# A change to a kernel

A Trainium2 kernel in raw Bass. Each change is traced through the code before it is run; then its result is given, and at the end why.

## The inputs

From the reference program:

~~~python
kernel_name = 'mk_sandwich_d1_jaxref_r8_128839'
_drawn_inputs = setup_inputs
def setup_inputs(seed: int=0):
    np.random.seed(seed)
    _w = jnp.asarray
    def _L0_attn_setup():
        import jax, jax.numpy as jnp
        import numpy as np
        INFTY_APPROX = 1e+30
        ROTARY_BASE = 10000.0
        ATTN_SCALE = 1.0 / 128.0
        def rope(x):
            T, D = (x.shape[-2], x.shape[-1])
            half = D // 2
            pos = jnp.arange(T, dtype=jnp.float32)[:, None]
            freqs = jnp.power(ROTARY_BASE, -jnp.arange(half, dtype=jnp.float32) / half)[None, :]
            rad = pos * freqs
            cos = jnp.cos(rad).astype(x.dtype)
            sin = jnp.sin(rad).astype(x.dtype)
            even, odd = jnp.split(x, 2, axis=-1)
            r_even = even * cos - odd * sin
            r_odd = even * sin + odd * cos
            return jnp.concatenate([r_even, r_odd], axis=-1)
        key = jax.random.key(seed)
        ks = jax.random.split(key, 5)
        B, T, M, H, D = (2, 256, 256, 16, 128)
        stddev = M ** (-0.5)
        return {'x': jax.random.normal(ks[0], (B, T, M), dtype=jnp.float32), 'wq': stddev * jax.random.normal(ks[1], (M, H, D), dtype=jnp.float32), 'wk': stddev * jax.random.normal(ks[2], (M, H, D), dtype=jnp.float32), 'wv': stddev * jax.random.normal(ks[3], (M, H, D), dtype=jnp.float32), 'wo': stddev * jax.random.normal(ks[4], (H, D, M), dtype=jnp.float32)}
    _L0_attn_in = _L0_attn_setup()
    def _L0_ffn_setup():
        import jax, jax.numpy as jnp
        import numpy as np
        ALPHA = 1.702
        LIMIT = 7.0
        TOP_K = 4
        B, S, H = (1, 128, 256)
        E, D = (16, 256)
        key = jax.random.key(seed)
        ks = jax.random.split(key, 7)
        s = 0.02
        return {'hidden_states': jax.random.normal(ks[0], (B, S, H), dtype=jnp.float32), 'router_weight': jax.random.normal(ks[1], (E, H), dtype=jnp.float32) * s, 'router_bias': jax.random.normal(ks[2], (E,), dtype=jnp.float32) * s, 'gate_up_proj': jax.random.normal(ks[3], (E, H, 2 * D), dtype=jnp.float32) * s, 'gate_up_proj_bias': jax.random.normal(ks[4], (E, 2 * D), dtype=jnp.float32) * s, 'down_proj': jax.random.normal(ks[5], (E, D, H), dtype=jnp.float32) * s, 'down_proj_bias': jax.random.normal(ks[6], (E, H), dtype=jnp.float32) * s}
    _L0_ffn_in = _L0_ffn_setup()
    _d = {'L0_attn_x': _L0_attn_in['x'], 'L0_attn_wq': _L0_attn_in['wq'], 'L0_attn_wk': _L0_attn_in['wk'], 'L0_attn_wv': _L0_attn_in['wv'], 'L0_attn_wo': _L0_attn_in['wo'], 'L0_ffn_router_weight': _L0_ffn_in['router_weight'], 'L0_ffn_router_bias': _L0_ffn_in['router_bias'], 'L0_ffn_gate_up_proj': _L0_ffn_in['gate_up_proj'], 'L0_ffn_gate_up_proj_bias': _L0_ffn_in['gate_up_proj_bias'], 'L0_ffn_down_proj': _L0_ffn_in['down_proj'], 'L0_ffn_down_proj_bias': _L0_ffn_in['down_proj_bias']}
    _x0 = _d['L0_attn_x']
    _d['L0_attn_x'] = jax.random.normal(jax.random.fold_in(jax.random.key(seed), 1), (4, 256, 256), dtype=_x0.dtype)
    del _x0
    return _d
def setup_inputs(seed=0):
    import zlib
    import numpy as np
    out = dict(_drawn_inputs(seed))
    spreads = {}
    factors = {}
    for name, (base, spread) in spreads.items():
        noise = np.random.default_rng([zlib.crc32(name.encode()), seed]).standard_normal(out[name].shape)
        drawn = base * np.exp(spread * noise) if base else spread * noise
        out[name] = jnp.asarray(drawn.astype(out[name].dtype))
    for name, factor in factors.items():
        out[name] = (out[name] * factor).astype(out[name].dtype)
    return out
~~~

## The kernel

This version passes the check below. Parts that the changes do not touch are left out, as marked.

~~~python
from contextlib import ExitStack
import numpy as np
import concourse.bass as bass
from concourse import mybir
F32 = mybir.dt.float32
F32R = mybir.dt.float32r
I32 = mybir.dt.int32
U32 = mybir.dt.uint32
ALU = mybir.AluOpType
ACT = mybir.ActivationFunctionType
AX_X = mybir.AxisListType.X
P = 128
B, T, M = 4, 256, 256
H, D = 16, 128
E, DF, TOP = 16, 256, 4
N = B * T
KM = M // P
TILES = N // P
SLOTS = B * H
LEAD = 4
# ... lines 21 to 26 left out
EARLY = ((N - T) * TOP - E * (P - 1) + P - 1) // P
# ... lines 28 to 35 left out
def block_kernel(nc, x_d, wq_d, wk_d, wv_d, wo_d, rw_d, rb_d, gu_d, gub_d, dn_d, dnb_d,
                 rope_cos_d, rope_sin_d, mask_d, ident_d, out_d):
    ctx = ExitStack()
    with ctx:
# ... lines 40 to 44 left out
        def part(name, shape, dt=F32):
            return scopes[-1].enter_context(nc.sbuf_tensor(name, shape, dt))
        x = sb("x", [P, TILES, M])
        xrow = sb("xrow", [P, TILES, ROW])
        xn = xrow[:, :, 0:M]
# ... lines 50 to 63 left out
        rwT = sb("rwT", [P, KM, E])
        rb = sb("rb", [P, E])
        blank = sb("blank", [P, ROW])
        before = sb("before", [P, P])
# ... lines 68 to 91 left out
        scopes.append(ExitStack())
        qk_h = part("qk_h", [P, H, 2, KM, D], F32R)
        qk_l = part("qk_l", [P, H, 2, KM, D], F32R)
        wv_h = part("wv_h", [P, H // 2, KM, 2 * D], F32R)
        wv_l = part("wv_l", [P, H // 2, KM, 2 * D], F32R)
        scopes.pop().close()
# ... lines 98 to 105 stand in the diff
        qkT = part("qkT", [P, QR, 2, T])
        score = part("score", [P, 2, P + T])
        row_bias = part("row_bias", [P, 2, 2])
        row_sum = part("row_sum", [P, 2, 2])
        row_rec = part("row_rec", [P, 2, 2])
# ... lines 111 to 116 stand in the diff
        wo_h = part("wo_h", [P, H, M], F32R)
        wo_l = part("wo_l", [P, H, M], F32R)
        scopes.append(ExitStack())
        raw_qk = [part(f"raw_qk{a}", [P, 2, KM, D]) for a in range(RAW)]
        raw_v = part("raw_v", [P, KM, 2 * D])
        raw_o = [part(f"raw_o{a}", [P, M]) for a in range(2)]
        scopes.pop().close()
        xT = part("xT", [P, KM, T])
# ... lines 125 to 139 left out
        xgT = sb("xgT", [P, XT, KM, P])
        gu_now = sb("gu_now", [P, 2, KM, 2, DF])
# ... lines 142 to 150 left out
        late_h = sb("late_h", [P, LATE, M], F32R)
        late_l = sb("late_l", [P, LATE, M], F32R)
        late_token = sb("late_token", [P, LATE, 2], I32)
        token = sb("token", [P, LATE])
        from_end = sb("from_end", [P, LATE, TILES])
        rows_d = nc.dram_tensor("rows_d", (BLANK + P, ROW), F32).ap()
# ... lines 157 to 163 stand in the diff
        ps_rank = [ps_spare[r + 1][:, 2 * E:4 * E] for r in range(B - 1)] + [bank[6][:, 0:2 * E]]
        ps_moeT = ps_spare[1:] + [bank[6]]
        ps_routeT = ps_spare[1:] + [bank[7]]
        ps_start = ps_spare[1:] + [bank[7]]
        ps_early_count = ps_spare[B - 1][:, 4 * E:5 * E]
        ps_early_table = ps_spare[B - 1]
        ps_count = bank[6][:, 2 * E:3 * E]
        ps_table = bank[6]
        ps_x = bank[0:2]
        ps_gu = bank[2:4]
        ps_y = bank[4:6]
        ps_out = [ps_y[i % 2] for i in range(TILE_MAX - 1)] + [ps_gu[TILE_MAX % 2]]
        ps_sum = bank[6:8] + bank[0:2]
# ... lines 177 to 204 left out
        pool_sin = sem("pool_sin")
# ... lines 206 to 217 left out
        act_pT = sem("act_pT")
        act_v = sem("act_v")
        act_oT = sem("act_oT")
# ... lines 221 to 234 left out
        dve_rope = sem("dve_rope")
        dve_max = sem("dve_max")
# ... lines 237 to 251 left out
        dve_table = sem("dve_table")
        dve_early_over = sem("dve_early_over")
        dve_early_plan = sem("dve_early_plan")
        dve_early_table = sem("dve_early_table")
# ... lines 256 to 263 left out
        pe_s = sem("pe_s")
        pe_pT = sem("pe_pT")
        pe_oT = sem("pe_oT")
        pe_v = sem("pe_v")
# ... lines 268 to 308 left out
        def entry(i, column):
            t, j = (early_table, i) if i < EARLY else (table, i - EARLY)
# ... lines 311 to 313 left out
        def _(sp):
# ... lines 315 to 335 left out
            def load_dn(e):
                sp.dma_start(dn_w[:, e, :, :], dn_rows[e]).then_inc(dma_dn, 16)
# ... lines 338 to 342 left out
            for h in range(RAW, H):
# ... lines 344 to 363 left out
            v_split(sp, H // 2 - 2)
            load_v(H // 2 - 1)
            for h in range(H - 4, H):
                sp.wait_ge(pool_o, h - 1)
                load_o(h)
            for j in range(H - 7, E * REGION // P // FILL_STEP):
# ... lines 370 to 376 left out
            for j in range(H // 2):
                sp.wait_ge(pe_qk, SLOTS - H + 2 * j + 2)
                load_gu(j)
                load_gu(E // 2 + j)
                if j == H // 2 - 1:
                    break
                sp.wait_ge(pe_v, (SLOTS - H) // 2 + j + 1)
                load_dn(j)
                load_dn(E // 2 + j)
            start_sum(2)
            def load_rows(i):
                row = sp.value_load(entry(i, 1), min_val=0, max_val=BLANK)
                if i >= XG:
                    sp.wait_ge(dma_sum[HOME[i - XG]], added(i - XG))
# ... lines 391 to 404 stand in the diff
            sp.wait_ge(dma_scatter, 16 * TILES * TOP)
            for i in range(EARLY, EARLY + 3):
                load_rows(i)
            start_sum(3)
            for i in range(EARLY + 3, EARLY + XG):
                load_rows(i)
# ... lines 411 to 413 left out
            for i in range(EARLY + XG, TILE_MAX):
                load_rows(i)
# ... lines 416 to 429 left out
        def _(pool):
# ... lines 431 to 448 left out
            def times_sine(n):
                pool.wait_ge(act_swap, n + 1)
                v = by_sin[:, n % 2, :].rearrange("p (b t) -> p b t", b=2)
                pool.tensor_tensor(v, v, rope_sin[:, :].unsqueeze(1).broadcast_to([P, 2, T]), ALU.mult).then_inc(pool_sin, 1)
# ... lines 453 to 459 left out
            def tables(part):
# ... lines 461 to 475 left out
                else:
                    pool.wait_ge(pool_table, 8)
                    pool.iota(xrow[:, :, TOKEN:TOKEN + 1].bitcast(I32), [[P, TILES], [0, 1]], base=0, channel_multiplier=1).then_inc(pool_table, 1)
                    pool.tensor_scalar(before[:, :], mask[:, P:T], 0.0, None, ALU.is_lt).then_inc(pool_table, 1)
                    pool.tensor_scalar(up_to[:, :, :], up_to[:, :, :], 0.0, None, ALU.is_ge).then_inc(pool_table, 1)
                    pool.memset(tile_edge[:, 0:1], -1.0).then_inc(pool_table, 1)
            power("x", 0)
# ... lines 483 to 490 stand in the diff
            low_qk(5)
            times_sine(3)
            low_o(0)
            pool.memset(blank[:, :], 0.0).then_inc(pool_blank, 1)
            pool.wait_ge(pool_blank, 1)
            pool.iota(blank[:, TOKEN:TOKEN + 1].bitcast(I32), [[0, 1]], base=N, channel_multiplier=1).then_inc(pool_blank, 1)
            for n in range(SLOTS):
                b, h = n // H, n % H
                if b == 0 and h >= 1 and h + 5 < H:
                    low_qk(h + 5)
                if n + LEAD < SLOTS:
                    times_sine(n + LEAD)
                if b == 0:
                    if h + 1 < H:
                        low_o(h + 1)
                    if h % 2 == 1 and h // 2 + 2 < H // 2:
# ... lines 507 to 554 left out
            for i in range(2, EARLY):
                add_rows(i)
            pool.wait_ge(dma_start, 16 * B)
            for i in range(EARLY, LAST):
# ... lines 559 to 562 left out
        def _(sc):
            def copy(out, in_):
                return sc.activation(out, in_, ACT.Copy)
            def high_qk(h):
                sc.wait_ge(dma_qk[h % RAW], 32 * (h // RAW) + 32)
                copy(qk_h[:, h, :, :, :], raw_qk[h % RAW][:, :, :, :]).then_inc(act_qk, 1)
            def high_v(g):
                sc.wait_ge(dma_v, 16 * g + 16)
                copy(wv_h[:, g, :, :], raw_v[:, :, :]).then_inc(act_wv, 1)
            def swap(n):
                sc.wait_ge(pe_qk, n + 1)
                if n >= 2:
                    sc.wait_ge(dve_rope, n - 1)
                copy(by_sin[0:64, n % 2, :], ps_qk[n % 2][64:128, :])
                copy(by_sin[64:128, n % 2, :], ps_qk[n % 2][0:64, :]).then_inc(act_swap, 1)
            def softmax_exp(n):
                sc.wait_ge(dve_max, n + 1)
                if n >= 2:
                    sc.wait_ge(pe_pT, n - 1)
                for i, (lo, hi) in enumerate([(0, P), (P, P + T)]):
                    e = sc.activation(prob[:, n % 2, lo:hi], score[:, n % 2, lo:hi], ACT.Exp,
                                      bias=row_bias[:, n % 2, i:i + 1], scale=-1.0,
                                      accum_out=row_sum[:, n % 2, i:i + 1])
                e.then_inc(act_exp, 1)
            def values(m):
                sc.wait_ge(pe_v, m + 1)
                if m >= 2:
                    sc.wait_ge(pe_oT, 2 * m - 2)
                copy(V[:, m % 2, :, :], ps_v[:, :].rearrange("p (s c) -> p s c", s=2)).then_inc(act_v, 1)
            def oT_high(n):
# ... lines 593 to 602 stand in the diff
                for i in range(2):
                    m = sc.activation(out[:, 2 * u + i, :], src[:, 2 * u + i, :], ACT.Identity,
                                      bias=shift[:, 2 * n + i:2 * n + i + 1], scale=rstd[:, 2 * n + i:2 * n + i + 1])
                    if each_tile is not None:
                        m.then_inc(each_tile, 1)
                if each_tile is None:
                    m.then_inc(act_norm, 1)
# ... lines 610 to 615 left out
            def xT_high(b):
                sc.wait_ge(pe_xT, b + 1)
                if b >= 2:
                    sc.wait_ge(pe_qk, H * (b - 1))
                    sc.wait_ge(pe_v, H // 2 * (b - 1))
                copy(xT_h[:, b % 2, :, :], ps_spare[b - 1][:, :].rearrange("p (k t) -> p k t", k=KM)).then_inc(act_xT, 1)
            def moeT_out(r):
                sc.wait_ge(pe_moeT, r + 1)
                if r:
                    sc.wait_ge(pe_logits, r)
                copy(xT[:, :, :], ps_moeT[r][:, :].rearrange("p (k t) -> p k t", k=KM)).then_inc(act_moeT, 1)
# ... lines 627 to 631 left out
            def routeT_out(r):
                sc.wait_ge(pe_routeT, r + 1)
                if r:
                    sc.wait_ge(pe_start, r)
                copy(routeT[:, :], ps_routeT[r][0:E, 0:2 * P]).then_inc(act_routeT, 1)
            def start_out(r):
# ... lines 638 to 640 left out
                copy(started[:, :, :], ps_start[r][:, :].rearrange("p (s m) -> p s m", s=2)).then_inc(act_start, 1)
            def load_table(function, c):
                sc.wait_ge(dma_ident, 16)
                sc.activation(idle[:, c:c + 1], ident[:, 0:1], function)
            def xgT_out(i):
                sc.wait_ge(pe_xgT, i + 1)
                if i >= XT:
                    sc.wait_ge(pe_gu, i - XT + 1)
                copy(xgT[:, i % XT, :, :], ps_x[i % 2][:, 0:KM * P].rearrange("p (k t) -> p k t", k=KM)).then_inc(act_xgT, 1)
            def gelu(i):
                sc.wait_ge(dve_gate, i + 1)
                if i >= 2:
                    sc.wait_ge(dve_act, i - 1)
                sc.activation(glu[:, i % 2, :, :], gate[:, i % 2, :, :], ACT.Gelu_apprx_sigmoid).then_inc(act_glu, 1)
            def place_gu(i):
                e = sc.value_load(entry(i, 0), min_val=0, max_val=E - 1)
                if i >= 2:
                    sc.wait_ge(pe_gu, i - 1)
                copy(gu_now[:, i % 2, 1, :, :], gu_w[:, bass.ds(e, 1), 1, :].rearrange("p o (d s) -> p (o s) d", s=2)).then_inc(act_gu, 1)
                return e
            def weigh(i, e):
                sc.wait_ge(pe_y, i + 1)
                if i >= LAST:
                    sc.activation(late_h[:, i - LAST, :], ps_out[i][:, 0:M], ACT.Copy,
                                  scale=xg[:, i % XG, bass.ds(e + M, 1)]).then_inc(act_y, 1)
                    return
                if i >= YR:
                    sc.wait_ge(dma_sum[HOME[i - YR]], added(i - YR))
                sc.activation(y[:, i % YR, :], ps_out[i][:, 0:M], ACT.Copy,
                              scale=xg[:, i % XG, bass.ds(e + M, 1)]).then_inc(act_y, 1)
            sc.dma_start(ident[:, :], ident_d).then_inc(dma_ident, 16)
# ... lines 672 to 682 stand in the diff
            high_qk(3)
            swap(1)
            values(0)
            high_v(1)
            swap(2)
            high_qk(4)
            swap(3)
# ... lines 690 to 696 stand in the diff
                if n + LEAD < SLOTS:
                    swap(n + LEAD)
                probT_out(n)
                if b == 0:
                    if h + 6 < H:
                        high_qk(h + 6)
                    if h % 2 == 0 and h // 2 + 2 < H // 2:
                        high_v(h // 2 + 2)
                    if h in (4, 5, 6):
                        normalise("x", h - 3, xn, x)
                if b < B - 1 and h == 9:
                    xT_high(b + 1)
                if b >= 1:
                    if h == 3:
                        normalise("b", b - 1, xn, x)
                    if h == 5:
                        if b == 1:
                            qk_split(sc, H - 1)
                            v_split(sc, H // 2 - 1)
                            sc.wait_ge(pool_o, H)
                        moeT_out(b - 1)
                    if h == 6:
                        expo_out(b - 1)
                    if h == (12 if b < B - 1 else 10):
                        routeT_out(b - 1)
                    if h == (13 if b < B - 1 else 11):
# ... lines 723 to 773 stand in the diff
                    xgT_out(i + 1)
                if i < TILE_MAX:
                    gelu(i)
                if i > EARLY:
                    weigh(i - 2, experts[i - 2])
                if EARLY + 4 <= i < EARLY + 8:
                    shift_x(i - EARLY - 4)
# ... lines 781 to 792 left out
        def _(dve):
# ... lines 794 to 812 left out
            def xT_low(b, ps):
                dve.wait_ge(act_xT, b + 1)
                dve.tensor_tensor(xT_l[:, b % 2, :, :], ps[:, :].rearrange("p (k t) -> p k t", k=KM),
                                  xT_h[:, b % 2, :, :].bitcast(F32), ALU.subtract).then_inc(dve_xT, 1)
            def cosine(n):
                dve.wait_ge(act_swap, n + 1)
                v = ps_qk[n % 2][:, :].rearrange("p (b t) -> p b t", b=2)
                dve.tensor_tensor(v, v, rope_cos[:, :].unsqueeze(1).broadcast_to([P, 2, T]), ALU.mult).then_inc(dve_cos, 1)
            def rotate(n):
                dve.wait_ge(pool_sin, n + 1)
                dve.wait_ge(dve_cos, n + 1)
                if n >= QR:
                    dve.wait_ge(pe_s, n - QR + 1)
                dve.tensor_tensor(qkT[:, n % QR, :, :].rearrange("p w t -> p (w t)"), ps_qk[n % 2][:, :], by_sin[:, n % 2, :],
                                  ALU.add).then_inc(dve_rope, 1)
            def row_max(n):
                dve.wait_ge(pe_s, n + 1)
                if n >= 2:
                    dve.wait_ge(act_exp, n - 1)
                dve.memset(row_sum[:, n % 2, :], 0.0)
                for i, (lo, hi) in enumerate([(0, P), (P, P + T)]):
                    m = dve.tensor_tensor_reduce(score[:, n % 2, lo:hi], ps_s[:, lo:hi], mask[:, P:T] if i == 0 else mask[:, :],
                                                 -1.0 / D, FILL, ALU.add, ALU.min, row_bias[:, n % 2, i:i + 1])
                m.then_inc(dve_max, 1)
            def normalise_prob(n):
                dve.wait_ge(act_exp, n + 1)
                dve.reciprocal(row_rec[:, n % 2, :], row_sum[:, n % 2, :]).then_inc(dve_rec, 1)
                dve.wait_ge(dve_rec, n + 1)
                for i, (lo, hi) in enumerate([(0, P), (P, P + T)]):
                    m = dve.tensor_scalar(prob[:, n % 2, lo:hi], prob[:, n % 2, lo:hi], row_rec[:, n % 2, i:i + 1],
                                          None, ALU.mult)
# ... lines 844 to 850 stand in the diff
                row_stats(ps_r[r % 2][:, :].rearrange("p (s m) -> p s m", s=2), "a", r, 0)
            def residual(r):
                n = NORMS.index(("a", r))
                dve.wait_ge(pool_rstd, n + 1)
                for i in range(2):
                    m = dve.scalar_tensor_tensor(out=x[:, 2 * r + i, :], in0=ps_r[r % 2][:, i * M:(i + 1) * M],
                                                 scalar=rstd[:, 2 * n + i:2 * n + i + 1], in1=x[:, 2 * r + i, :],
                                                 op0=ALU.mult, op1=ALU.add)
                m.then_inc(dve_taken, 1)
                dve.wait_ge(dve_taken, r + 1)
                row_stats(x, "b", r)
            def small_tables():
# ... lines 863 to 866 left out
                dve.tensor_copy(rwT[:, :, :], small[:, 4 * E:6 * E].rearrange("p (k e) -> p k e", k=KM)).then_inc(dve_small, 1)
# ... lines 868 to 929 left out
            def leave_out_early():
                chain(dve.tensor_scalar(before_end[:, :], before_end[:, :], float(EARLY), 0.0, ALU.add, ALU.max))
# ... lines 932 to 938 left out
            def early_table_out():
                dve.wait_ge(pe_early_table, 1)
                dve.tensor_copy(early_table[0:1, 0:2 * P], ps_early_table[0:1, 0:2 * P]).then_inc(dve_early_table, 1)
# ... lines 942 to 958 left out
            def table_out():
                dve.wait_ge(pe_table, 1)
                dve.tensor_copy(table[0:1, 0:2 * P], ps_table[0:1, 0:2 * P]).then_inc(dve_table, 1)
# ... lines 962 to 971 left out
            def place_gu(i):
                e = dve.value_load(entry(i, 0), min_val=0, max_val=E - 1)
                if i >= 2:
                    dve.wait_ge(pe_gu, i - 1)
                dve.tensor_copy(gu_now[:, i % 2, 0, :, :],
                                gu_w[:, bass.ds(e, 1), 0, :].rearrange("p o (d s) -> p (o s) d", s=2)).then_inc(dve_gu, 1)
                return e
            def clamp(i, e):
# ... lines 980 to 992 left out
            def gated(i):
                dve.wait_ge(act_glu, i + 1)
                dve.wait_ge(dve_up, i + 1)
                if i >= AR:
                    dve.wait_ge(pe_y, i - AR + 1)
                dve.scalar_tensor_tensor(out=act[:, i % AR, :, :], in0=up[:, i % 2, :, :], scalar=1.0 + LIMIT,
                                         in1=glu[:, i % 2, :, :], op0=ALU.min, op1=ALU.mult).then_inc(dve_act, 1)
            dve.memset(qkT[:, 0, :, :], 0.0).then_inc(dve_idle, 1)
            dve.wait_ge(dma_x[0], 16)
            row_stats(x, "x", 0)
            low_qk(0)
            xT_low(0, ps_s)
            low_qk(1)
# ... lines 1006 to 1015 stand in the diff
            rotate(2)
            cosine(3)
# ... lines 1018 to 1024 stand in the diff
                if n + 1 < SLOTS:
                    normalise_prob(n + 1)
                if b == 0:
                    if h + 1 < H:
                        high_o(h + 1)
# ... lines 1030 to 1034 left out
                if b >= 1:
                    if h == 1:
                        attn_stats(b - 1)
                    if h == 2:
                        residual(b - 1)
# ... lines 1040 to 1042 left out
                        share(b - 1)
                        place(b - 1)
                if b == B - 1:
                    if h == 8:
                        count_early()
                    if h == 9:
# ... lines 1049 to 1056 stand in the diff
                    row_max(n + 2)
# ... lines 1058 to 1084 stand in the diff
            plan_tiles()
            clamp(5, experts[5])
            gated(5)
            experts[7] = place_gu(7)
            table_out()
            clamp(6, experts[6])
            gated(6)
# ... lines 1092 to 1101 stand in the diff
                dve.wait_ge(dve_token, 1)
                dve.tensor_tensor(from_end[:, :, :], full_edge[:, :].unsqueeze(1).broadcast_to([P, LATE, TILES]),
                                  token[:, :].unsqueeze(2).broadcast_to([P, LATE, TILES]), ALU.subtract).then_inc(dve_token, 1)
                dve.wait_ge(dve_token, 2)
            def which_token(j, u):
                tiles = slice(2 * u, 2 * u + 2)
# ... lines 1108 to 1114 left out
            for i in range(EARLY, TILE_MAX):
                if i + 1 < TILE_MAX:
                    experts[i + 1] = place_gu(i + 1)
                clamp(i, experts[i])
                gated(i)
                if i == EARLY + 10:
                    token_rows()
                if EARLY + 10 < i <= EARLY + 10 + 4 * LATE:
                    which_token((i - EARLY - 11) // 4, (i - EARLY - 11) % 4)
                if i - 2 >= LAST:
                    late_low(i - 2 - LAST, experts[i - 2])
            for j in range(LATE - 2, LATE):
                late_low(j, experts[LAST + j])
# ... lines 1128 to 1150 left out
        def _(pe):
# ... lines 1152 to 1157 left out
            def qk_chunk(n):
                b, h = n // H, n % H
# ... lines 1160 to 1163 left out
                if n >= 2:
                    pe.wait_ge(dve_rope, n - 1)
                for w in range(2):
                    m = product(ps_qk[n % 2][:, w * T:(w + 1) * T],
                                [(qk_h[:, h, w, k, :], qk_l[:, h, w, k, :], xT_h[:, b % 2, k, :], xT_l[:, b % 2, k, :])
                                 for k in range(KM)])
                m.then_inc(pe_qk, 1)
            def v_half(m, s):
                b, g = m // (H // 2), m % (H // 2)
# ... lines 1173 to 1180 left out
                v = product(ps_v[:, s * T:(s + 1) * T], [(xT_h[:, b % 2, k, cols], xT_l[:, b % 2, k, cols], wv_h[:, g, k, :], wv_l[:, g, k, :])
                                                         for k in range(KM)])
                if s == 1:
                    v.then_inc(pe_v, 1)
            def scores(n):
                pe.wait_ge(dve_rope, n + 1)
                if n:
                    pe.wait_ge(dve_max, n)
                pe.matmul(ps_s[:, 0:P], qkT[:, n % QR, 0, 0:P], qkT[:, n % QR, 1, 0:P], start=True, stop=True)
                pe.matmul(ps_s[:, P:P + T], qkT[:, n % QR, 0, P:T], qkT[:, n % QR, 1, :],
                          start=True, stop=True).then_inc(pe_s, 1)
            def turn_prob(n):
                pe.wait_ge(dve_norm, n + 1)
                if n:
                    pe.wait_ge(act_pT, n)
                for i in range(3):
                    m = pe.transpose(ps_pT[:, i * P:(i + 1) * P], prob[:, n % 2, i * P:(i + 1) * P], ident[:, :])
                m.then_inc(pe_pT, 1)
            def weigh_values(n):
# ... lines 1200 to 1210 stand in the diff
                pe.wait_ge(dve_oT, n + 1)
                if b == 0:
                    pe.wait_ge(pool_o, h + 1)
                if b == 1 and h == 0:
                    pe.wait_ge(dve_xT, 2)
                if b >= 2 and h == 0:
                    pe.wait_ge(act_start, b - 1)
                for s in range(2):
                    m = product(ps_r[b % 2][:, s * M:(s + 1) * M],
                                [(oT_h[:, n % 2, s * P:(s + 1) * P], oT_l[:, n % 2, s * P:(s + 1) * P], wo_h[:, h, :], wo_l[:, h, :])],
                                first=(h == 0 and s == 0), last=(h == H - 1))
                m.then_inc(pe_r, 1)
            def turn_rows(u, ps):
                for s in range(2):
                    for k in range(KM):
                        m = pe.transpose(ps[:, k * T + s * P:k * T + (s + 1) * P], xn[:, 2 * u + s, k * P:(k + 1) * P], ident[:, :])
# ... lines 1227 to 1234 left out
            def turn_moe(r):
                pe.wait_ge(act_norm, APPLIED.index(("b", r)) + 1)
                pe.wait_ge(dve_taken, r + 1)
                turn_rows(r, ps_moeT[r]).then_inc(pe_moeT, 1)
            def small_tables():
# ... lines 1240 to 1244 left out
                for k in range(KM):
                    m = pe.transpose(small[:, (4 + k) * E:(5 + k) * E], rw[:, k * P:(k + 1) * P], ident[0:E, 0:E])
                m.then_inc(pe_small, 1)
            def router_logits(r):
                pe.wait_ge(act_moeT, r + 1)
                pe.wait_ge(dve_small, 1)
                if r == B - 1:
                    pe.wait_ge(dve_taken, B)
                for t in range(2):
                    for k in range(KM):
                        m = pe.matmul(ps_logits[r][:, t * E:(t + 1) * E], xT[:, k, t * P:(t + 1) * P], rwT[:, k, :],
                                      start=(k == 0), stop=(k == KM - 1))
                m.then_inc(pe_logits, 1)
            def ranks(r):
                tiles = slice(2 * r, 2 * r + 2)
                pe.wait_ge(pool_table, 12)
                pe.wait_ge(dve_earlier, r + 1)
                pe.matmul(ps_rank[r], before[:, :], chosen[:, tiles, :].rearrange("p t e -> p (t e)"), start=True, stop=False)
                pe.matmul(ps_rank[r], ones[:, :], earlier[:, tiles, :].rearrange("p t e -> p (t e)"),
                          start=False, stop=True).then_inc(pe_rank, 1)
# ... lines 1265 to 1273 left out
            def counts():
                pe.wait_ge(dve_earlier, B)
                pe.matmul(ps_count, ones[:, :], earlier[:, TILES, :], start=True, stop=True).then_inc(pe_count, 1)
            def turn_route(r):
# ... lines 1278 to 1294 left out
            def keep_busy(lhs, rhs, count, out=bank[4]):
# ... lines 1296 to 1302 left out
            def turn_tile(i):
                pe.wait_ge(dma_xg[i % XG], 16 * (i // XG + 1))
                if i >= 2:
                    pe.wait_ge(act_xgT, i - 1)
                for k in range(KM):
                    m = pe.transpose(ps_x[i % 2][:, k * P:(k + 1) * P], xg[:, i % XG, k * P:(k + 1) * P], ident[:, :])
                m.then_inc(pe_xgT, 1)
            def gate_up(i):
# ... lines 1311 to 1315 left out
                for s in range(2):
                    for r in range(2):
                        for k in range(KM):
                            m = pe.matmul(ps_gu[i % 2][:, (2 * s + r) * P:(2 * s + r + 1) * P],
                                          gu_now[:, i % 2, k, s, r * P:(r + 1) * P],
                                          xgT[:, i % XT, k, :], start=(k == 0), stop=(k == KM - 1))
# ... lines 1322 to 1340 left out
            turn_rows(0, ps_s).then_inc(pe_xT, 1)
            qk_chunk(0)
            qk_chunk(1)
            v_half(0, 0)
            v_half(0, 1)
            qk_chunk(2)
# ... lines 1347 to 1369 stand in the diff
                    small_tables()
                if b >= 1:
                    if h == 4:
                        turn_moe(b - 1)
                    if h == 5:
                        router_logits(b - 1)
                    if h == 6:
                        if b == B - 1:
                            early_counts()
                        ranks(b - 1)
                if b == B - 1 and h == 12:
                    early_plan()
                if b < B - 1 and h == 8:
                    turn_x(b + 1)
                if b >= 1:
                    if h == (11 if b < B - 1 else 9):
                        turn_route(b - 1)
# ... lines 1387 to 1413 stand in the diff
            turn_tile(7)
            gate_up(6)
            table_rows()
            down(5)
            start_sums(B - 1)
            turn_tile(8)
            gate_up(7)
            down(6)
            gate_up(8)
            down(7)
            pe.wait_ge(dve_table, 1)
            turn_tile(EARLY)
            for i in range(EARLY, TILE_MAX + 2):
                if i + 1 < TILE_MAX:
                    turn_tile(i + 1)
                if i < TILE_MAX:
                    gate_up(i)
                if i > EARLY:
# ... lines 1432 to 1456 left out
def _tables():
    half = D // 2
    freqs = np.power(np.float32(10000.0), -np.arange(half, dtype=np.float32) / np.float32(half)).astype(np.float32)
    rad = (freqs[:, None] * np.arange(T, dtype=np.float32)[None, :]).astype(np.float32)
    cos, sin = np.cos(rad).astype(np.float32), np.sin(rad).astype(np.float32)
    mask = np.zeros((P, T), np.float32)
# ... lines 1463 to 1469 left out
def kernel(**inputs):
# ... lines 1471 to 1478 left out
    args.append(nc.dram_tensor("out_0_dram", (B, T, M), F32, kind="ExternalOutput").ap())
# ... lines 1480 to 1482 left out
~~~

## The check

Each version is built for the chip and then run in the instruction-level simulator with its race detector on. The run must end, and the outputs must be finite and agree with the reference within bounds. A version can fail by a data race, a semaphore race, a deadlock, NaN or inf, wrong values, a read of memory that it has not written, or a refusal by the build. The simulator fills memory that was never written with NaN and refuses most reads of bytes that still belong to an earlier tile.

## Change 1, to the kernel above

~~~diff
--- before.py
+++ after.py
@@ -98,8 +98,8 @@
         gu_w = sb("gu_w", [P, E, KM, 2 * DF])
         dn_w = sb("dn_w", [P, E, 2, M])
         scopes.append(ExitStack())
-        xT_h = part("xT_h", [P, 2, KM, T], F32R)
-        xT_l = part("xT_l", [P, 2, KM, T], F32R)
+        xT_parts = part("xT_parts", [P, 2, 2, KM, T], F32R)
+        xT_h, xT_l = xT_parts[:, :, 0, :, :], xT_parts[:, :, 1, :, :]
         rope_cos = part("rope_cos", [P, T])
         rope_sin = part("rope_sin", [P, T])
         by_sin = part("by_sin", [P, 2, 2 * T])
@@ -111,6 +111,7 @@
         mask = part("mask", [P, T])
         prob = part("prob", [P, 2, P + T])
         probT = part("probT", [P, P + T])
+        turned = [probT[:, :]] * (SLOTS - 1) + [score[:, 0, :]]
         V = part("V", [P, 2, 2, 2 * D])
         oT_h = part("oT_h", [P, 2, T], F32R)
         oT_l = part("oT_l", [P, 2, T], F32R)
@@ -157,7 +158,9 @@
         sum_d = [nc.dram_tensor(f"sum{i}_d", (N + P, M), F32).ap() for i in range(SUMS)]
         bank = [ctx.enter_context(nc.psum_tensor(f"bank{i}", [P, 512], F32)) for i in range(8)]
         ps_qk = bank[0:2]
-        ps_s, ps_pT, ps_oT, ps_v = bank[2:6]
+        ps_s, ps_pT = bank[2:4]
+        ps_v = bank[5]
+        ps_oT = [bank[4]] * (SLOTS - 1) + [bank[5]]
         ps_r = bank[6:8]
         ps_spare = [bank[6 + (u + 1) % 2] for u in range(B)]
         ps_logits = [ps_spare[r + 1][:, 0:2 * E] for r in range(B - 1)] + [bank[7][:, 0:2 * E]]
@@ -391,14 +394,14 @@
                 sp.dma_start(xg[:, i % XG, :], rows_d[bass.ds(row, P), :]).then_inc(dma_xg[i % XG], 16)
             sp.wait_ge(dve_early_table, 1)
             sp.wait_ge(dma_scatter, 16 * (TILES - 2) * TOP)
+            sp.wait_ge(pe_v, (SLOTS - H) // 2)
+            for i in range(3):
+                load_rows(i)
             sp.wait_ge(pe_v, SLOTS // 2)
+            load_dn(H // 2 - 1)
+            load_dn(E - 1)
             sp.wait_ge(pool_sin, SLOTS)
             sp.wait_ge(dve_rope, SLOTS)
-            sp.wait_ge(pe_s, SLOTS)
-            for i in range(3):
-                load_rows(i)
-            load_dn(H // 2 - 1)
-            load_dn(E - 1)
             for i in range(3, EARLY):
                 load_rows(i)
             sp.wait_ge(dve_table, 1)
@@ -483,8 +486,8 @@
             low_qk(2)
             pool.wait_ge(dma_rope, 32)
             times_sine(0)
+            times_sine(1)
             low_qk(3)
-            times_sine(1)
             low_v(1)
             times_sine(2)
             low_qk(4)
@@ -593,10 +596,10 @@
                 sc.wait_ge(pe_oT, n + 1)
                 if n >= 2:
                     sc.wait_ge(pe_r, n - 1)
-                copy(oT_h[:, n % 2, :], ps_oT[:, 0:T]).then_inc(act_oT, 1)
+                copy(oT_h[:, n % 2, :], ps_oT[n][:, 0:T]).then_inc(act_oT, 1)
             def probT_out(n):
                 sc.wait_ge(pe_pT, n + 1)
-                copy(probT[:, :], ps_pT[:, 0:P + T]).then_inc(act_pT, 1)
+                copy(turned[n], ps_pT[:, 0:P + T]).then_inc(act_pT, 1)
             def normalise(kind, u, out, src, each_tile=None):
                 n = NORMS.index((kind, u))
                 sc.wait_ge(pool_shift, n + 1)
@@ -672,11 +675,11 @@
             sc.dma_start(rope_cos[:, :], rope_cos_d).then_inc(dma_rope, 16)
             sc.dma_start(rope_sin[:, :], rope_sin_d).then_inc(dma_rope, 16)
             sc.dma_start(mask[:, :], mask_d).then_inc(dma_mask, 16)
+            normalise("x", 0, xn, x)
             high_qk(0)
-            normalise("x", 0, xn, x)
-            high_qk(1)
             sc.wait_ge(pe_xT, 1)
             copy(xT_h[:, 0, :, :], ps_s[:, :].rearrange("p (k t) -> p k t", k=KM)).then_inc(act_xT, 1)
+            high_qk(1)
             high_v(0)
             high_qk(2)
             swap(0)
@@ -690,7 +693,7 @@
             high_qk(5)
             softmax_exp(0)
             softmax_exp(1)
-            for n in range(SLOTS):
+            for n in range(SLOTS - 3):
                 b, h = n // H, n % H
                 if n % 2 == 0 and n:
                     values(n // 2)
@@ -723,51 +726,58 @@
                         start_out(b - 1)
                 if n + 2 < SLOTS:
                     softmax_exp(n + 2)
-                if n + 3 == SLOTS:
-                    load_table(ACT.Gelu_apprx_sigmoid, 0)
-                if n == SLOTS - 1:
-                    sc.wait_ge(dve_early_table, 1)
-                    sc.wait_ge(dma_gu, 16 * E)
-                    xgT_out(0)
-                    experts = {0: place_gu(0)}
                 oT_high(n)
             def place_tile(i):
                 experts[i] = place_gu(i)
                 xgT_out(i)
+            probT_out(SLOTS - 3)
+            softmax_exp(SLOTS - 1)
+            oT_high(SLOTS - 3)
+            values(SLOTS // 2 - 1)
+            probT_out(SLOTS - 2)
+            sc.wait_ge(dve_early_table, 1)
+            sc.wait_ge(dma_gu, 16 * E)
+            experts = {0: place_gu(0)}
+            probT_out(SLOTS - 1)
+            oT_high(SLOTS - 2)
+            xgT_out(0)
+            oT_high(SLOTS - 1)
             place_tile(1)
+            load_table(ACT.Gelu_apprx_sigmoid, 0)
+            place_tile(2)
             gelu(0)
-            place_tile(2)
             place_tile(3)
             gelu(1)
             normalise("b", B - 1, xn, x)
+            weigh(0, experts[0])
+            moeT_out(B - 1)
             gelu(2)
-            moeT_out(B - 1)
-            weigh(0, experts[0])
             weigh(1, experts[1])
-            gelu(3)
+            place_tile(4)
             load_table(ACT.Exp, 1)
-            place_tile(4)
             expo_out(B - 1)
             load_table(ACT.Gelu_apprx_sigmoid, 2)
             weigh(2, experts[2])
             place_tile(5)
+            gelu(3)
             gelu(4)
             weigh(3, experts[3])
+            routeT_out(B - 1)
             place_tile(6)
-            routeT_out(B - 1)
             gelu(5)
             weigh(4, experts[4])
             place_tile(7)
             gelu(6)
-            place_tile(8)
             weigh(5, experts[5])
             start_out(B - 1)
+            place_tile(8)
             gelu(7)
             weigh(6, experts[6])
+            sc.wait_ge(dve_table, 1)
+            experts[EARLY] = place_gu(EARLY)
             gelu(8)
             weigh(7, experts[7])
-            sc.wait_ge(dve_table, 1)
-            place_tile(EARLY)
+            xgT_out(EARLY)
             for i in range(EARLY, TILE_MAX + 2):
                 if i + 1 < TILE_MAX:
                     experts[i + 1] = place_gu(i + 1)
@@ -844,7 +854,7 @@
                 m.then_inc(dve_norm, 1)
             def oT_low(n):
                 dve.wait_ge(act_oT, n + 1)
-                dve.tensor_tensor(oT_l[:, n % 2, :], ps_oT[:, 0:T], oT_h[:, n % 2, :].bitcast(F32),
+                dve.tensor_tensor(oT_l[:, n % 2, :], ps_oT[n][:, 0:T], oT_h[:, n % 2, :].bitcast(F32),
                                   ALU.subtract).then_inc(dve_oT, 1)
             def attn_stats(r):
                 dve.wait_ge(pe_r, H * (r + 1))
@@ -1006,10 +1016,10 @@
             low_v(0)
             dve.wait_ge(dma_rope, 32)
             cosine(0)
+            rotate(0)
+            cosine(1)
+            rotate(1)
             high_o(0)
-            cosine(1)
-            rotate(0)
-            rotate(1)
             dve.wait_ge(dma_mask, 16)
             row_max(0)
             cosine(2)
@@ -1018,7 +1028,7 @@
             row_max(1)
             normalise_prob(0)
             rotate(3)
-            for n in range(SLOTS):
+            for n in range(SLOTS - 3):
                 b, h = n // H, n % H
                 if n >= 1:
                     oT_low(n - 1)
@@ -1049,8 +1059,6 @@
                         plan_early()
                     if h == 10:
                         leave_out_early()
-                    if h == 13:
-                        early_table_out()
                 if b < B - 1 and h == 10:
                     xT_low(b + 1, ps_spare[b])
                 if n + 2 < SLOTS:
@@ -1058,27 +1066,35 @@
                 if n + LEAD < SLOTS:
                     cosine(n + LEAD)
                     rotate(n + LEAD)
+            early_table_out()
+            oT_low(SLOTS - 4)
+            row_max(SLOTS - 1)
+            normalise_prob(SLOTS - 2)
+            normalise_prob(SLOTS - 1)
+            oT_low(SLOTS - 3)
             dve.wait_ge(dma_gu, 16 * E)
             experts = {0: place_gu(0)}
+            oT_low(SLOTS - 2)
+            experts[1] = place_gu(1)
             oT_low(SLOTS - 1)
-            experts[1] = place_gu(1)
+            attn_stats(B - 1)
+            dve.wait_ge(pe_pT, SLOTS)
             clamp(0, experts[0])
-            attn_stats(B - 1)
             experts[2] = place_gu(2)
+            residual(B - 1)
             clamp(1, experts[1])
+            gated(0)
             experts[3] = place_gu(3)
-            residual(B - 1)
-            gated(0)
             gated(1)
             clamp(2, experts[2])
+            gated(2)
             experts[4] = place_gu(4)
-            gated(2)
-            clamp(3, experts[3])
             choose(B - 1)
-            gated(3)
             share(B - 1)
             place(B - 1)
+            clamp(3, experts[3])
             experts[5] = place_gu(5)
+            gated(3)
             clamp(4, experts[4])
             gated(4)
             experts[6] = place_gu(6)
@@ -1092,10 +1108,10 @@
             experts[8] = place_gu(8)
             clamp(7, experts[7])
             gated(7)
+            dve.wait_ge(dve_table, 1)
+            experts[EARLY] = place_gu(EARLY)
             clamp(8, experts[8])
             gated(8)
-            dve.wait_ge(dve_table, 1)
-            experts[EARLY] = place_gu(EARLY)
             def token_rows():
                 dve.wait_ge(dma_token, 16 * LATE)
                 dve.tensor_copy(token[:, :], late_token[:, :, 0]).then_inc(dve_token, 1)
@@ -1200,11 +1216,11 @@
                 a, v = n % 2, n // 2 % 2
                 pe.wait_ge(act_pT, n + 1)
                 pe.wait_ge(act_v, n // 2 + 1)
-                if n:
+                if 0 < n < SLOTS - 1:
                     pe.wait_ge(dve_oT, n)
-                pe.matmul(ps_oT[:, 0:T], V[:, v, 0, a * D:(a + 1) * D], probT[:, 0:T], start=True, stop=False,
+                pe.matmul(ps_oT[n][:, 0:T], V[:, v, 0, a * D:(a + 1) * D], turned[n][:, 0:T], start=True, stop=False,
                           skip_group_check=True)
-                pe.matmul(ps_oT[:, P:T], V[:, v, 1, a * D:(a + 1) * D], probT[:, T:T + P], start=False, stop=True,
+                pe.matmul(ps_oT[n][:, P:T], V[:, v, 1, a * D:(a + 1) * D], turned[n][:, T:T + P], start=False, stop=True,
                           skip_group_check=True).then_inc(pe_oT, 1)
             def output_rows(n):
                 b, h = n // H, n % H
@@ -1347,23 +1363,14 @@
             scores(0)
             qk_chunk(3)
             scores(1)
-            for n in range(SLOTS):
+            for n in range(SLOTS - 3):
                 b, h = n // H, n % H
                 if n + LEAD < SLOTS:
                     qk_chunk(n + LEAD)
-                early = n > SLOTS - LEAD
-                if early and n + 2 < SLOTS:
-                    scores(n + 2)
                 turn_prob(n)
                 if n >= 1:
                     output_rows(n - 1)
-                if n == SLOTS - 1:
-                    pe.wait_ge(dve_early_table, 1)
-                    pe.wait_ge(dve_rope, SLOTS)
-                    pe.wait_ge(dve_max, SLOTS)
-                    turn_tile(0)
-                if not early:
-                    scores(n + 2)
+                scores(n + 2)
                 if n // 2 + 1 < SLOTS // 2:
                     v_half(n // 2 + 1, n % 2)
                 if b == 0 and h == 4:
@@ -1387,27 +1394,40 @@
                     if h == (12 if b < B - 1 else 10):
                         start_sums(b - 1)
                 weigh_values(n)
+            scores(SLOTS - 1)
+            turn_prob(SLOTS - 3)
+            output_rows(SLOTS - 4)
+            weigh_values(SLOTS - 3)
+            v_half(SLOTS // 2 - 1, 1)
+            turn_prob(SLOTS - 2)
+            output_rows(SLOTS - 3)
+            turn_prob(SLOTS - 1)
+            weigh_values(SLOTS - 2)
+            pe.wait_ge(dve_rope, SLOTS)
+            turn_tile(0)
+            weigh_values(SLOTS - 1)
+            output_rows(SLOTS - 2)
             turn_tile(1)
+            output_rows(SLOTS - 1)
             gate_up(0)
-            output_rows(SLOTS - 1)
             turn_tile(2)
             gate_up(1)
             turn_tile(3)
             gate_up(2)
-            gate_up(3)
             pe.wait_ge(dma_dn, 16 * E)
             down(0)
+            turn_moe(B - 1)
             down(1)
-            turn_moe(B - 1)
+            router_logits(B - 1)
             turn_tile(4)
-            router_logits(B - 1)
+            gate_up(3)
+            counts()
+            ranks(B - 1)
             down(2)
             turn_tile(5)
-            counts()
-            ranks(B - 1)
             gate_up(4)
+            turn_route(B - 1)
             down(3)
-            turn_route(B - 1)
             turn_tile(6)
             gate_up(5)
             down(4)
~~~

### Trace

1. Hunks in order:
- `xT_h`/`xT_l` become slices of `xT_parts` [P,2,2,KM,T].
- `turned` sends slot 63 to `score[:, 0, :]`.
- `ps_oT` becomes a list: bank 4, and bank 5 for slot 63.
- SP loads rows 0..2 after `pe_v` 24, and the `pe_s` wait goes.
- Pool `times_sine(1)` moves ahead of `low_qk(3)`.
- ACT, DVE and PE prologues are reordered; their loops stop at n=60 and slots 61..63 are unrolled.
- In the tail, `place_gu`, `clamp`, `gated`, `weigh`, `counts`, `ranks` and `turn_route` move.
- DVE gains `wait_ge(pe_pT, SLOTS)`, and `weigh_values(63)` loses its `dve_oT` wait.

2. Space and shape. The old pair was 2·(2·2·256·4) = 8192 B, and `xT_parts` is 8192 B. `xT_h[:, b % 2, :, :]` still has three dims, partition first. Slot 0 now holds high and low in one 4096 B run. The total does not grow.

3. Are xg rows 0..2 safe at `pe_v` 24? Batch 2 uses slot 0 and batch 3 uses slot 1. `v_half(23, 1)` is issued at n=45 and `qk_chunk(47)` at n=43. Matmuls complete in program order by the Trainium skill's TensorE page, so `pe_v` 24 covers every reader of slot 0. The address of `xg` is left out. If it starts with the freed scope, three rows fit 4096 B for ROW up to 341. The interleaving fits that purpose.

4. Rows 3..8: EARLY = (3072−2032+127)//128 = 9. `xT_parts`, the two ropes and `by_sin` span 14336 B; nine rows stay below `qkT` for ROW up to 398. `pe_v` 32 covers slot 1, and `dve_rope` 64 covers cosine and `by_sin`. Dropping `pe_s` matters only if rows reach `qkT`, which the same start address would rule out. `load_dn(7)` and `load_dn(15)` keep `pe_v` 32.

5. Prologue. `times_sine(1)` needs `swap(1)`, which needs `pe_qk` 2: heads 0 and 1, split by ACT and DVE. ACT's earlier `high_qk(3)` needs load 3, which a ring of two or more slots ties only to heads before 3. `low_qk(3)` on Pool is not a condition of it. DVE `rotate(0)` needs `pool_sin` 1, and `low_qk(2)` stands before it. No cycle closes here. The ACT copy of `xT_h` still follows `pe_xT` 1, with `normalise` ahead of it.

6. Counts at the cut, n=60. PE has issued `scores(62)` and `v_half(31, 0)`, and `early_plan` falls at h=12, inside the loop. ACT has done `softmax_exp(62)` and `values(30)`; DVE has done `oT_low(59)`, `row_max(62)`, `normalise_prob(61)`. `rotate(63)` was at n=59. The unrolled code supplies scores 63, turns 61..63, `v_half(31, 1)`, exp 63, values 31, probT 61..63, `oT_low` 60..63 and norms 62, 63: each once. `early_table_out` needs `early_plan`, whose PE predecessors need only `dve_oT` 60, `dve_max` 62 and `dve_norm` 61, all issued earlier on DVE.

7. Does `normalise_prob(63)` ahead of `oT_low(61)` lock? It needs `act_exp` 64; ACT needs `pe_pT` 62 and `dve_max` 64. `turn_prob(61)` follows only `scores(63)`, and `row_max(63)` is earlier on DVE. PE's `output_rows(60)` needs `dve_oT` 61, also earlier. It advances. `turn_prob(63)` needs `act_pT` 63, and ACT's `probT_out(62)` needs `values(31)`, whose `v_half(31, 1)` is issued earlier.

8. Slot 63 buffers. Score slot 0 was last written by `row_max(62)` and read by ACT's exp 62. `probT_out(63)` is the later ACT write, after `pe_pT` 64, which follows `dve_norm` 64 and `act_exp` 64. PE reads `turned[63]` after `act_pT` 64. Row 63's own score is slot 1. Bank 5 held `ps_v`: `act_v` 32 is awaited before the matmul. With bank 4 untouched by slot 63, `oT_low(62)` may still read it. The first `down` writes bank 4 after `output_rows(62)`, which waited `dve_oT` 63; `down(1)` writes bank 5 after `dve_oT` 64.

9. Removed `dve_max` 64 on PE: `turn_prob(63)` waits `dve_norm` 64, behind `act_exp` 64, which waited `dve_max` 64. Bank 2 is therefore free for `gate_up(0)`. Bank 3 is free through `act_pT` 64. Banks 0 and 1 for `turn_tile` follow `dve_rope` 64.

10. Can MoE buffers overlay score slot 0 or `probT`? `place_gu(1)` on DVE now precedes `oT_low(63)`, knowing only `act_oT` 63, and `xgT_out(0)` may run beside `weigh_values(63)`. If what DVE's `place_gu(1)` or ACT's `xgT_out(0)` writes lay on score slot 0 this would race. The allocations between `xT` and `xgT` are left out, so no overlap is shown. `clamp(0)` follows `pe_r` 64 through `attn_stats(3)`, which covers `prob` and `score`.

11. Tail. ACT `place_tile(2)` needs `pe_gu` 1 and `turn_tile(2)`, both before any gelu. `gated(0)` needs `gelu(0)`; `down(0)` needs `gated(0)`. `moeT_out(3)` needs `turn_moe(3)` after `down(0)`; `gelu(2)` follows it. `gated(2)` then lets DVE reach `choose(3)`; `router_logits(3)` needs only `act_moeT` 4. `place_tile(4)` needs `pe_gu` 3 and `turn_tile(4)`. `ranks(3)` needs `choose(3)`, and `gate_up(3)` before it needs placement 3, done. `place(3)` then allows `clamp(3)`, `gated(3)`, `down(3)`; `turn_route(3)` needs `place(3)` at most.

12. Middle and end. `start_out(3)` follows `weigh(5)`; `turn_tile(8)` follows `start_sums(3)`, and `gate_up(7)` needs placement 7 only, beside `clamp(5)`. `place_gu(9)` needs `pe_gu` 8, and `gate_up(7)` does not depend on `clamp(8)`. ACT and DVE both wait `dve_table` before `value_load`. `gate_up(8)` reads `gu_now` slot 0 while tile 9 fills slot 1.

13. PSUM 6 and 7: `early_table_out` moves to after the loop, but bank 6 is next written by `turn_moe(3)`, behind `dve_taken` 4. `counts` before `ranks` keeps its order in bank 6.

14. No printed line yields a fault. The riskiest new access is the slot 63 transpose in `score[:, 0, :]`, closed for its writer by exp 62 and for its reader by `pe.wait_ge(act_pT, n + 1)`; the residual doubt is the unseen overlay, which could be a race. The forecast is a pass.

Verdict before the run: it passes the check (chance of passing: 73 in 100).

### Result

The version passed the check. It also gave the right result on a Trainium2 chip.

## Why change 1 passed

A near version failed with a data race:

~~~text
RaceCondition: Single-core race (core 0)
WRITE(dn_w) without proper synchronization with prior op READ(wv_h) which is PE instruction #2022, but this WRITE is only synchronized with PE instructions through #2004. The current op is SDMA packets on HWDGE queue of SP (qSPDynamicHW) engines 0,1,2,3,4,5,6,7,8,9,10,11,12,13,14,15 (#136 on engine 0).
Prior Instruction I-10728 :  PE Matmult out=[dt.float32@bank5_set+256:[[512, 128], [1, 256]]] in=[dt.float32r@wv_h_set+3584:[[4096, 128], [1, 256]], dt.float32r@xT_parts_set+1664:[[2048, 128], [1, 128]]] start_tensor_calc=False stop_tensor_calc=False tile_size=(128, 128) tile_position=(0, 0) 
[cut]
~~~

From that version to this one:

~~~diff
--- before.py
+++ after.py
@@ -398,7 +398,7 @@
             for i in range(3):
                 load_rows(i)
+            sp.wait_ge(pe_v, SLOTS // 2)
             load_dn(H // 2 - 1)
             load_dn(E - 1)
-            sp.wait_ge(pe_v, SLOTS // 2)
             sp.wait_ge(pool_sin, SLOTS)
             sp.wait_ge(dve_rope, SLOTS)
~~~

The easiest place to break is SP's hoisted pair `load_dn(H // 2 - 1)` and `load_dn(E - 1)`. The change lifts them above the `pool_sin` and `dve_rope` waits and above the removed `pe_s` wait, but leaves them below `sp.wait_ge(pe_v, SLOTS // 2)`, that is `pe_v` 32.

The near version issued both before that wait. SP's own loop had by then waited only for (64−16)/2+6+1 = 31, so the new `pe_v` 24 wait added nothing for them. The message names WRITE(dn_w) against a PE read of `wv_h` at element 3584 = 7·512, head pair 7. `xT_parts` at 1664 = 1024+512+128 is slot 1, low part, second row half, and the output is bank 5 plus 256. This fits `v_half(31, 1)`, whose completion makes `pe_v` 32. Which of the two loads wrote is not printed.

The message shows that `dn_w` covers bytes of the closed-scope `wv_h`. Its rule decides: a DMA write over another tensor's bytes must be ordered after the last read. Rows 0 to 2 may stand earlier: `v_half(23, 1)`, the last V read of `xT_parts` slot 0, is covered by 24, and the loop's `pe_qk` 64 covers the QK reads. Rows 3 to 8 follow 32. Where `xg` lies is not printed.

The trace in hindsight. The forecast was right. Step 4 touches the deciding place in one clause, "`load_dn(7)` and `load_dn(15)` keep `pe_v` 32", without naming `wv_h` or why 31 would be too low. Step 14 ranks the `score[:, 0, :]` write as riskiest instead.

Step 11 is false in "`router_logits(3)` needs only `act_moeT` 4": the code also waits for `dve_small` 1 and, at r = 3, `dve_taken` 4. Both come earlier, so the order still holds. Step 1 is false in "ACT, DVE and PE prologues are reordered": the diff changes nothing in PE's prologue before its loop, and the third prologue reordered is Pool's. Step 6 is false in "need only": `scores(62)` also waits for `dve_rope` 63, which `rotate(62)` gives earlier on DVE, so its conclusion holds.

Steps 3, 4 and 10 rest on the unprinted places of `xg`, `gu_now` and `xgT`; in step 11, "`turn_route(3)` needs `place(3)` at most", and in step 12, "`gate_up(7)` needs placement 7 only", rest on left-out lines. The pass settles the overlay doubt of step 10 for the simulator; the separate right result on the chip shows only that run.

To carry over. When loads are hoisted over a scope's reused bytes, take for each load the last reader of the bytes it overwrites, and check that the count awaited before it includes that very read: here 32, where 31 was one short.
